# A change to a kernel

A Trainium2 kernel in raw Bass. Each change is traced through the code before it is run; then its result is given, and at the end why.

## The inputs

From the reference program:

~~~python
kernel_name = 'mk_adj_resnorm_d1_adj_1024_81715f'
_drawn_inputs = setup_inputs
def setup_inputs(seed: int = 0):
    np.random.seed(seed)
    _w = jnp.asarray
    def _rec_inputs():
        import jax
        import jax.numpy as jnp
        _gk = jax.random.key(seed)
        x = -0.0002422 + 1 * jax.random.normal(jax.random.fold_in(_gk, 1), (128, 64, 1024), jnp.float32)
        _a = jax.random.bernoulli(jax.random.fold_in(_gk, 2), 0.0625, (128, 64, 64))
        _a = jnp.logical_or(_a, jnp.swapaxes(_a, -1, -2))
        _a = jnp.logical_or(_a, jnp.eye(64, dtype=bool))
        adj = _a.astype(jnp.int32)
        return x, adj
    x, adj = _rec_inputs()
    def _L0_gnn_setup():
        import jax, jax.numpy as jnp
        import numpy as np
        IN_DIM = 1024
        OUT_DIM = 1024
        BATCH = 256
        NUM_OBJS = 100
        key = jax.random.key(seed)
        k1, k2, k3, k4, k5 = jax.random.split(key, 5)
        stdv = 1.0 / np.sqrt(OUT_DIM)
        feature = jax.random.normal(k1, (BATCH, NUM_OBJS, IN_DIM), dtype=jnp.float32)
        graph = jax.random.randint(k2, (BATCH, NUM_OBJS, NUM_OBJS), 0, 2, dtype=jnp.int32)
        weight = jax.random.uniform(k3, (IN_DIM, OUT_DIM), dtype=jnp.float32, minval=-stdv, maxval=stdv)
        wq = jax.random.uniform(k4, (IN_DIM, OUT_DIM), dtype=jnp.float32, minval=-stdv, maxval=stdv)
        wk = jax.random.uniform(k5, (IN_DIM, OUT_DIM), dtype=jnp.float32, minval=-stdv, maxval=stdv)
        return {'feature': feature, 'graph': graph, 'weight': weight, 'wq': wq, 'wk': wk}
    _L0_gnn_all = _L0_gnn_setup()
    _L0_gnn_in = {k: v for k, v in _L0_gnn_all.items() if k in ('weight', 'wq', 'wk', )}
    del _L0_gnn_all
    return {
        "x": x,
        "adj": adj,
        "L0_gnn_weight": _L0_gnn_in["weight"],
        "L0_gnn_wq": _L0_gnn_in["wq"],
        "L0_gnn_wk": _L0_gnn_in["wk"],
    }
def setup_inputs(seed=0):
    import zlib
    import numpy as np
    out = dict(_drawn_inputs(seed))
    spreads = {}
    factors = {}
    for name, (base, spread) in spreads.items():
        noise = np.random.default_rng([zlib.crc32(name.encode()), seed]).standard_normal(out[name].shape)
        drawn = base * np.exp(spread * noise) if base else spread * noise
        out[name] = jnp.asarray(drawn.astype(out[name].dtype))
    for name, factor in factors.items():
        out[name] = (out[name] * factor).astype(out[name].dtype)
    return out
~~~

## The kernel

This version passes the check below.

~~~python
import concourse.bass as bass
from concourse import mybir
from contextlib import ExitStack
P = 128
D = 1024
NODES = 64
ROWS = 8192
TILES = 4
GROUPS = ROWS // (TILES * P)
C = D // P
H = 512
EPS = 1e-5
BYTES = 4
def graph_attention_resnorm(nc: bass.Bass, x, x_t, adj_t, w_v, wq_t, wk_t, out):
    f32 = mybir.dt.float32
    f32r = mybir.dt.float32r
    i32 = mybir.dt.int32
    ALU = mybir.AluOpType
    ACT = mybir.ActivationFunctionType
    X = mybir.AxisListType.X
    ctx = ExitStack()
    with ctx:
        top = [(nc.sbuf_base + 31) // 32 * 32]
        def place(name, shape, dtype, at=None):
            size = BYTES
            for n in shape[1:]:
                size *= n
            offset = top[0] if at is None else at
            if at is None:
                top[0] += (size + 31) // 32 * 32
            return nc.alloc_sbuf_tensor_at(name, shape, dtype, offset=offset)
        KIB = 1024
        a0 = top[0]
        raw_wq = place("raw_wq", [P, 2, C, H], f32)
        raw_wk = place("raw_wk", [P, C, D], f32)
        m_hi = place("m_hi", [P, C, D], f32r, a0)
        m_lo = place("m_lo", [P, C, D], f32r, a0 + 32 * KIB)
        b0 = top[0]
        wk_hi = place("wk_hi", [P, C, D], f32r)
        wk_lo = place("wk_lo", [P, C, D], f32r)
        wv_hi = place("wv_hi", [P, C, D], f32r, b0)
        wv_lo = place("wv_lo", [P, C, D], f32r, b0 + 32 * KIB)
        c0 = top[0]
        wq_hi = place("wq_hi", [P, 2, C, H], f32r)
        wq_lo = place("wq_lo", [P, 2, C, H], f32r)
        xt_hi = place("xt_hi", [P, C, TILES * P], f32r, c0)
        yt = place("yt", [P, 2, TILES, 2, P], f32r, c0 + 16 * KIB)
        rows_a = place("rows_a", [P, D], f32, c0 + 24 * KIB)
        rows_b = place("rows_b", [P, D], f32, c0 + 28 * KIB)
        xt_lo = place("xt_lo", [P, C, TILES * P], f32r, c0 + 32 * KIB)
        v_split = place("v_split", [P, 2, 2, D], f32r, c0 + 48 * KIB)
        landing = place("landing", [P, 2, 4, P], f32)
        rows_c = place("rows_c", [P, D], f32)
        attn = place("attn", [P, TILES, 2, 2, NODES], f32r)
        gathered = place("gathered", [P, 2, D], f32)
        adj_int = place("adj_int", [P, TILES, NODES], i32)
        edge = place("edge", [P, TILES, NODES], f32)
        score = place("score", [P, TILES, NODES], f32)
        peak = place("peak", [P, TILES], f32)
        total = place("total", [P, TILES], f32)
        inv_total = place("inv_total", [P, TILES], f32)
        stats = place("stats", [P, TILES, 2, 6], f32)
        mean_var = place("mean_var", [P, TILES, 2], f32)
        var_eps = place("var_eps", [P, TILES], f32)
        rstd = place("rstd", [P, TILES], f32)
        minus_half = place("minus_half", [P, 1], f32)
        assert top[0] <= nc.sbuf_usable_end, (top[0], nc.sbuf_usable_end)
        ROWS_OF = [0, 1, 0, 2]
        rows = [rows_a, rows_b, rows_c]
        psum = ctx.enter_context(nc.psum_tensor("psum", [P, 8, H], f32))
        proj = [psum[:, 0, :], psum[:, 1, :]]
        score_sum = psum[:, 2:4, :].rearrange("p b (t n) -> p (b t) n", t=2)
        attended = [psum[:, 4 + 2 * b:6 + 2 * b, :].rearrange("p h n -> p (h n)") for b in range(2)]
        GRAPHS = [slice(0, NODES), slice(NODES, 2 * NODES)]
        def sem(name):
            return ctx.enter_context(nc.semaphore(name))
        raw_w_loaded = [sem(f"raw_w_loaded{n}") for n in range(4 * C)]
        w_hi_split, w_lo_split = sem("w_hi_split"), sem("w_lo_split")
        m_done, m_hi_ready, m_lo_ready = sem("m_done"), sem("m_hi_ready"), sem("m_lo_ready")
        landed = [sem(f"landed{n}") for n in range(2)]
        land_hi_split, land_lo_split = sem("land_hi_split"), sem("land_lo_split")
        y_done, y_hi_ready, y_lo_ready = sem("y_done"), sem("y_hi_ready"), sem("y_lo_ready")
        scores_done = sem("scores_done")
        xt_front_free = sem("xt_front_free")
        v_done, v_hi_ready, v_lo_ready = sem("v_done"), sem("v_hi_ready"), sem("v_lo_ready")
        attn_hi_ready, attn_ready = sem("attn_hi_ready"), sem("attn_ready")
        attended_done, gathered_ready = sem("attended_done"), sem("gathered_ready")
        residual_added = sem("residual_added")
        adj_loaded, edge_ready = sem("adj_loaded"), sem("edge_ready")
        scores_read = sem("scores_read")
        shifted, exp_done, softmax_step = sem("shifted"), sem("exp_done"), sem("softmax_step")
        stats_done, aggregated, var_ready = sem("stats_done"), sem("aggregated"), sem("var_ready")
        half_set, rstd_ready, normed = sem("half_set"), sem("rstd_ready"), sem("normed")
        rows_loaded = [sem(f"rows_loaded{n}") for n in range(3)]
        rows_stored = [sem(f"rows_stored{n}") for n in range(3)]
        def wait(eng, semaphore, count):
            if not isinstance(count, int) or count > 0:
                eng.wait_ge(semaphore, count)
        X0, W0 = 0, 2 * TILES
        X_PARTS = 2 * TILES
        def x_part(g, t, part):
            if isinstance(g, int) and g == 0:
                return X0 + 2 * t + part
            return g * X_PARTS + (2 * C + 2 * t + part)
        def rows_uses(g, t):
            return g * 2 + t // 2 if ROWS_OF[t] == 0 else g
        def land_count(g, t, part):
            if isinstance(g, int):
                return 16 * (x_part(g, t, part) // 2 + 1)
            return g * (16 * X_PARTS // 2) + 16 * (C + t + 1)
        def m_item(k):
            return 4 * (k // 8) + k % 4, k % 8 // 4
        W_PARTS = []
        for d in range(C):
            W_PARTS.append((raw_wq[:, 0, d, :], wq_hi[:, 0, d, :], wq_lo[:, 0, d, :], wq_t[0, d]))
            for h in range(2):
                o = slice(h * H, h * H + H)
                W_PARTS.append((raw_wk[:, d, o], wk_hi[:, d, o], wk_lo[:, d, o], wk_t[d, :, o]))
        for d in range(C):
            W_PARTS.append((raw_wq[:, 1, d, :], wq_hi[:, 1, d, :], wq_lo[:, 1, d, :], wq_t[1, d]))
        def every_group(eng, body):
            body(0, False, True)
            with eng.Fori(1, GROUPS - 1) as g:
                body(g, True, True)
            body(GROUPS - 1, True, False)
        block = ctx.enter_context(nc.Block())
        @block.sync
        def _(sp):
            def land(item, source):
                wait(sp, land_lo_split, item - 1)
                sp.dma_start(landing[:, item % 2, :, :].rearrange("p c n -> p (c n)"), source)\
                  .then_inc(landed[item % 2], 16)
            def land_x(g, t):
                for part in range(2):
                    wait(sp, land_lo_split, x_part(g, t, part) - 1)
                    sp.dma_start(landing[:, part, :, :], x_t[g, t, part]).then_inc(landed[part], 16)
            def load_rows(g, t):
                b = ROWS_OF[t]
                wait(sp, rows_stored[b], rows_uses(g, t) * 16)
                sp.dma_start(rows[b][:, :], x[g, t]).then_inc(rows_loaded[b], 16)
            def store_rows(g, t):
                b = ROWS_OF[t]
                wait(sp, normed, g * TILES + (t + 1))
                sp.dma_start(out[g, t], rows[b][:, :]).then_inc(rows_stored[b], 16)
            for n, (raw, _, _, source) in enumerate(W_PARTS):
                sp.dma_start(raw, source).then_inc(raw_w_loaded[n], 16)
            sp.dma_start(adj_int[:, :, :], adj_t[0]).then_inc(adj_loaded, 16)
            for t in range(TILES):
                land_x(0, t)
            for h in range(2):
                for c in range(C):
                    land(W0 + h * C + c, w_v[h, c])
            sp.wait_ge(m_done, 2 * C)
            def group(g, before, more):
                if more:
                    land_x(g + 1, 0)
                if before:
                    store_rows(g - 1, 2)
                    store_rows(g - 1, 3)
                for t in (0, 1, 3):
                    load_rows(g, t)
                if more:
                    land_x(g + 1, 1)
                    land_x(g + 1, 2)
                store_rows(g, 0)
                load_rows(g, 2)
                if more:
                    land_x(g + 1, 3)
                    sp.wait_ge(edge_ready, g + 1)
                    sp.dma_start(adj_int[:, :, :], adj_t[g + 1]).then_inc(adj_loaded, 16)
                store_rows(g, 1)
            every_group(sp, group)
            store_rows(GROUPS - 1, 2)
            store_rows(GROUPS - 1, 3)
            for b in range(3):
                sp.wait_ge(rows_stored[b], 16 * GROUPS * ROWS_OF.count(b))
        @block.tensor
        def _(pe):
            def passes(dst, left, right, first, last):
                nc.tensor.matmul(dst, left[0], right[0], start=first, stop=False)
                nc.tensor.matmul(dst, left[0], right[1], start=False, stop=False)
                return nc.tensor.matmul(dst, left[1], right[0], start=False, stop=last)
            def m_passes(k, d):
                i, h = m_item(k)
                q = slice(i % 4 * P, i % 4 * P + P)
                return passes(psum[:, k % 8, :], (wq_hi[:, i // 4, d, q], wq_lo[:, i // 4, d, q]),
                              (wk_hi[:, d, h * H:(h + 1) * H], wk_lo[:, d, h * H:(h + 1) * H]), d == 0, d == C - 1)
            for d in range(C):
                for k in range(8):
                    if k % 4 == 0:
                        pe.wait_ge(w_lo_split, 3 * d + 2 + k // 4)
                    last = m_passes(k, d)
                    if d == C - 1:
                        last.then_inc(m_done, 1)
            for k in range(8, 16):
                pe.wait_ge(m_lo_ready, k - 7)
                if k == 8:
                    pe.wait_ge(w_lo_split, 4 * C)
                for d in range(C):
                    last = m_passes(k, d)
                last.then_inc(m_done, 1)
            def y(g, oc):
                if oc < 2:
                    wait(pe, v_lo_ready, g * 8 + (oc - 1))
                else:
                    pe.wait_ge(y_lo_ready, g * 8 + (oc - 1))
                if isinstance(g, int) and g == 0 and oc in (0, 4):
                    pe.wait_ge(m_lo_ready, 12 if oc == 0 else 16)
                for c in range(C):
                    if oc == 0 and c % 4 == 0:
                        pe.wait_ge(land_lo_split, x_part(g, TILES - 1, c // 4) + 1)
                    o = slice(oc * P, oc * P + P)
                    last = passes(proj[oc % 2], (m_hi[:, c, o], m_lo[:, c, o]), (xt_hi[:, c, :], xt_lo[:, c, :]),
                                  c == 0, c == C - 1)
                last.then_inc(y_done, 1)
            def scores(g, oc):
                if oc == 0:
                    wait(pe, scores_read, g * 1)
                pe.wait_ge(y_lo_ready, g * 8 + (oc + 1))
                for t in range(TILES):
                    r = slice(t * P, t * P + P)
                    y_both = yt[:, oc % 2, t, :, :].rearrange("p s n -> p (s n)")
                    nc.tensor.matmul(score_sum[:, t, :], xt_hi[:, oc, r], y_both,
                                     start=(oc == 0 and t % 2 == 0), stop=False, skip_group_check=True)
                    last = nc.tensor.matmul(score_sum[:, t, :], xt_lo[:, oc, r], y_both,
                                            start=False, stop=(oc == C - 1 and t % 2 == 1), skip_group_check=True)
                last.then_inc(scores_done, 1)
            def v(g, t, h):
                if t == 0:
                    pe.wait_ge(y_lo_ready, g * 8 + (7 + h))
                else:
                    pe.wait_ge(v_lo_ready, g * 8 + (2 * t + h - 1))
                if isinstance(g, int) and g == 0 and t == 0:
                    pe.wait_ge(land_lo_split, W0 + C * (h + 1))
                r, o = slice(t * P, t * P + P), slice(h * H, h * H + H)
                for c in range(C):
                    last = passes(proj[h], (xt_hi[:, c, r], xt_lo[:, c, r]), (wv_hi[:, c, o], wv_lo[:, c, o]),
                                  c == 0, c == C - 1)
                    if h == 1 and c == 3:
                        last.then_inc(xt_front_free, 1)
                last.then_inc(v_done, 1)
            def attend(g, t):
                wait(pe, gathered_ready, g * 16 + 4 * t)
                if t == 0:
                    pe.wait_ge(attn_ready, g + 1)
                for h in range(2):
                    o = slice(h * H, h * H + H)
                    pe.wait_ge(v_lo_ready, g * 8 + (2 * t + h + 1))
                    for b in range(2):
                        last = nc.tensor.matmul(attended[b][:, o], attn[:, t, b, :, :].rearrange("p s n -> p (s n)"),
                                                v_split[:, t % 2, b, o], start=True, stop=True)
                    last.then_inc(attended_done, 1)
            def group(g, before, more):
                y(g, 0)
                y(g, 1)
                if before:
                    attend(g - 1, TILES - 1)
                scores(g, 0)
                for oc in range(2, C):
                    y(g, oc)
                    scores(g, oc - 1)
                v(g, 0, 0)
                scores(g, C - 1)
                v(g, 0, 1)
                for t in range(1, TILES):
                    v(g, t, 0)
                    if not more and t == TILES - 1:
                        attend(g, t - 1)
                        v(g, t, 1)
                    else:
                        v(g, t, 1)
                        attend(g, t - 1)
            every_group(pe, group)
            attend(GROUPS - 1, TILES - 1)
        @block.scalar
        def _(act):
            def high(dst, src):
                return nc.scalar.activation(dst, src, ACT.Copy)
            def m_high(k):
                i, h = m_item(k)
                act.wait_ge(m_done, k + 1)
                high(m_hi[:, i, h * H:(h + 1) * H], psum[:, k % 8, :]).then_inc(m_hi_ready, 1)
            def x_high(g, t, part):
                act.wait_ge(landed[part], land_count(g, t, part))
                high(xt_hi[:, 4 * part:4 * part + 4, t * P:t * P + P], landing[:, part, :, :])\
                    .then_inc(land_hi_split, 1)
            for n, (raw, w_hi, _, _) in enumerate(W_PARTS):
                act.wait_ge(raw_w_loaded[n], 16)
                high(w_hi, raw).then_inc(w_hi_split, 1)
            for k in range(8):
                m_high(k)
            for k in range(8, 16):
                x_high(0, (k - 8) // 2, k % 2)
                m_high(k)
            def wv_high(n):
                item = W0 + n
                act.wait_ge(landed[item % 2], 16 * (item // 2 + 1))
                high(wv_hi[:, n % C, n // C * H:(n // C + 1) * H],
                     landing[:, item % 2, :, :].rearrange("p c n -> p (c n)")).then_inc(land_hi_split, 1)
            def v_high(g, t, h):
                act.wait_ge(v_done, g * 8 + (2 * t + h + 1))
                if h == 0:
                    wait(act, attended_done, g * 8 + (2 * t - 2))
                for b, rows_b in enumerate(GRAPHS):
                    high(v_split[rows_b, t % 2, b, h * H:(h + 1) * H], proj[h][rows_b, :]).then_inc(v_hi_ready, 1)
            def gather(g, t):
                for h in range(2):
                    act.wait_ge(attended_done, g * 8 + (2 * t + h + 1))
                    o = slice(h * H, h * H + H)
                    for part in range(2):
                        wait(act, residual_added, g * 16 + (4 * t + 2 * h + part - 3))
                        for b in range(2):
                            last = nc.scalar.activation(gathered[GRAPHS[b], part, o], attended[b][GRAPHS[part], o],
                                                        ACT.Copy)
                        last.then_inc(gathered_ready, 1)
            def group(g, before, more):
                for oc in range(C):
                    act.wait_ge(y_done, g * 8 + (oc + 1))
                    wait(act, scores_done, g * 8 + (oc - 1))
                    high(yt[:, oc % 2, :, 0, :], proj[oc % 2].rearrange("p (t n) -> p t n", t=TILES))\
                        .then_inc(y_hi_ready, 1)
                    if not before:
                        wv_high(2 * oc)
                        wv_high(2 * oc + 1)
                    elif oc == 1:
                        gather(g - 1, TILES - 1)
                for t in range(TILES):
                    v_high(g, t, 0)
                    if more:
                        act.wait_ge(xt_front_free, g * TILES + (t + 1))
                        x_high(g + 1, t, 0)
                        act.wait_ge(v_done, g * 8 + (2 * t + 2))
                        x_high(g + 1, t, 1)
                    if not more and t == TILES - 1:
                        gather(g, t - 1)
                    v_high(g, t, 1)
                    if t == 0:
                        act.wait_ge(shifted, g + 1)
                        nc.scalar.activation(score[:, :, :], score[:, :, :], ACT.Exp).then_inc(exp_done, 1)
                    elif more or t < TILES - 1:
                        gather(g, t - 1)
            every_group(act, group)
            gather(GROUPS - 1, TILES - 1)
        @block.vector
        def _(dve):
            def low(dst, src, hi):
                return nc.vector.tensor_tensor(dst, src, hi.bitcast(f32), ALU.subtract)
            def m_low(k):
                i, h = m_item(k)
                o = slice(h * H, h * H + H)
                dve.wait_ge(m_hi_ready, k + 1)
                low(m_lo[:, i, o], psum[:, k % 8, :], m_hi[:, i, o]).then_inc(m_lo_ready, 1)
            def x_low(g, t, part):
                dve.wait_ge(land_hi_split, x_part(g, t, part) + 1)
                c, r = slice(4 * part, 4 * part + 4), slice(t * P, t * P + P)
                low(xt_lo[:, c, r], landing[:, part, :, :], xt_hi[:, c, r]).then_inc(land_lo_split, 1)
            for n, (raw, w_hi, w_lo, _) in enumerate(W_PARTS):
                dve.wait_ge(w_hi_split, n + 1)
                low(w_lo, raw, w_hi).then_inc(w_lo_split, 1)
            for k in range(8):
                m_low(k)
            for k in range(8, 16):
                x_low(0, (k - 8) // 2, k % 2)
                m_low(k)
            def wv_low(n):
                item = W0 + n
                o = slice(n // C * H, (n // C + 1) * H)
                dve.wait_ge(land_hi_split, item + 1)
                low(wv_lo[:, n % C, o], landing[:, item % 2, :, :].rearrange("p c n -> p (c n)"), wv_hi[:, n % C, o])\
                    .then_inc(land_lo_split, 1)
            def v_low(g, t, h):
                o = slice(h * H, h * H + H)
                for b in range(2):
                    dve.wait_ge(v_hi_ready, g * 16 + (4 * t + 2 * h + b + 1))
                    last = low(v_split[GRAPHS[1 - b], t % 2, b, o], proj[h][GRAPHS[b], :],
                               v_split[GRAPHS[b], t % 2, b, o])
                last.then_inc(v_lo_ready, 1)
            STEPS = 6
            def wide(column):
                return column.unsqueeze(2).to_broadcast([P, TILES, NODES])
            def step(g, n):
                dve.wait_ge(softmax_step, g * STEPS + n)
            def softmax_shift(g):
                dve.wait_ge(adj_loaded, g * 16 + 16)
                nc.vector.tensor_scalar(edge[:, :, :], adj_int[:, :, :], 0.0, None, ALU.not_equal)\
                    .then_inc(edge_ready, 1)
                dve.wait_ge(scores_done, g * 8 + 8)
                for s in GRAPHS:
                    last = nc.vector.tensor_copy(score[s, :, :], score_sum[s, :, P + s.start:P + s.stop])
                last.then_inc(softmax_step, 1)
                step(g, 1)
                for s in GRAPHS:
                    last = nc.vector.tensor_tensor(score[s, :, :], score_sum[s, :, s], score[s, :, :], ALU.add)
                last.then_inc(scores_read, 1)
                dve.wait_ge(scores_read, g + 1)
                dve.wait_ge(edge_ready, g + 1)
                flat = score[:, :, :].rearrange("p t n -> p (t n)")
                nc.vector.scalar_tensor_tensor(flat, flat, 0.0, edge[:, :, :].rearrange("p t n -> p (t n)"),
                                               ALU.max, ALU.mult).then_inc(softmax_step, 1)
                step(g, 2)
                nc.vector.reduce_max(peak[:, :], score[:, :, :], X).then_inc(softmax_step, 1)
                step(g, 3)
                nc.vector.tensor_tensor(score[:, :, :], score[:, :, :], wide(peak[:, :]), ALU.subtract)\
                    .then_inc(shifted, 1)
            def softmax_finish(g):
                dve.wait_ge(exp_done, g + 1)
                nc.vector.reduce_sum(total[:, :], score[:, :, :], X).then_inc(softmax_step, 1)
                step(g, 4)
                nc.vector.reciprocal(inv_total[:, :], total[:, :]).then_inc(softmax_step, 1)
                step(g, 5)
                nc.vector.tensor_tensor(score[:, :, :], score[:, :, :], wide(inv_total[:, :]), ALU.mult)\
                    .then_inc(softmax_step, 1)
                step(g, 6)
                wait(dve, attended_done, g * 8)
                for b in range(2):
                    for half in (b, 1 - b):
                        last = nc.vector.tensor_copy(attn[GRAPHS[half], :, b, 0, :], score[GRAPHS[b], :, :])
                last.then_inc(attn_hi_ready, 1)
                dve.wait_ge(attn_hi_ready, g + 1)
                for b in range(2):
                    for half in range(2):
                        last = low(attn[GRAPHS[half], :, b, 1, :], score[GRAPHS[b], :, :], attn[GRAPHS[b], :, b, 0, :])
                last.then_inc(attn_ready, 1)
            def residual(g, t):
                b = ROWS_OF[t]
                dve.wait_ge(rows_loaded[b], rows_uses(g, t) * 16 + 16)
                for h in range(2):
                    o = slice(h * H, h * H + H)
                    for part in range(2):
                        n = 4 * t + 2 * h + part + 1
                        dve.wait_ge(gathered_ready, g * 16 + n)
                        if part:
                            dve.wait_ge(residual_added, g * 16 + (n - 1))
                        nc.vector.tensor_tensor(rows[b][:, o], gathered[:, part, o], rows[b][:, o], ALU.add)\
                            .then_inc(residual_added, 1)
                    dve.wait_ge(residual_added, g * 16 + n)
                    nc.vector.bn_stats(stats[:, t, h, :], rows[b][:, o]).then_inc(stats_done, 2)
                dve.wait_ge(w_lo_split, 4 * C)
                dve.wait_ge(stats_done, g * 16 + n)
                nc.vector.bn_aggr(mean_var[:, t, :], stats[:, t, :, :].rearrange("p h s -> p (h s)"))\
                    .then_inc(aggregated, 1)
                dve.wait_ge(aggregated, g * TILES + (t + 1))
                nc.vector.tensor_scalar(var_eps[:, t:t + 1], mean_var[:, t, 1:2], EPS, None, ALU.add)\
                    .then_inc(var_ready, 1)
            def normalise(g, t):
                dve.wait_ge(rstd_ready, g * TILES + (t + 1))
                r = rows[ROWS_OF[t]]
                nc.vector.tensor_scalar(r[:, :], r[:, :], mean_var[:, t, 0:1], rstd[:, t:t + 1],
                                        ALU.subtract, ALU.mult).then_inc(normed, 1)
            def group(g, before, more):
                for oc in range(C):
                    dve.wait_ge(y_hi_ready, g * 8 + (oc + 1))
                    low(yt[:, oc % 2, :, 1, :], proj[oc % 2].rearrange("p (t n) -> p t n", t=TILES),
                        yt[:, oc % 2, :, 0, :]).then_inc(y_lo_ready, 1)
                    if not before:
                        wv_low(2 * oc)
                        wv_low(2 * oc + 1)
                    elif oc == 0:
                        normalise(g - 1, 2)
                    elif oc == 1:
                        residual(g - 1, 3)
                    elif oc == 2:
                        normalise(g - 1, 3)
                for t in range(TILES):
                    v_low(g, t, 0)
                    if t == 0:
                        softmax_shift(g)
                    if t >= 2:
                        normalise(g, t - 2)
                    if more:
                        x_low(g + 1, t, 0)
                        x_low(g + 1, t, 1)
                    early = not more and t == TILES - 1
                    if early:
                        residual(g, t - 1)
                    v_low(g, t, 1)
                    if t == 0:
                        softmax_finish(g)
                    elif not early:
                        residual(g, t - 1)
            every_group(dve, group)
            normalise(GROUPS - 1, 2)
            residual(GROUPS - 1, 3)
            normalise(GROUPS - 1, 3)
        @block.gpsimd
        def _(pool):
            nc.gpsimd.memset(minus_half[:, :], -0.5).then_inc(half_set, 1)
            pool.wait_ge(half_set, 1)
            def group(g, before, more):
                for t in range(TILES):
                    pool.wait_ge(var_ready, g * TILES + (t + 1))
                    nc.gpsimd.tensor_tensor(rstd[:, t:t + 1], var_eps[:, t:t + 1], minus_half[:, :], ALU.pow)\
                        .then_inc(rstd_ready, 1)
            every_group(pool, group)
def kernel(x, adj, L0_gnn_weight, L0_gnn_wq, L0_gnn_wk):
    import numpy as np
    import concourse.bacc as bacc
    from concourse.bass_utils import run_bass_kernel_spmd
    x = np.asarray(x)
    shape = x.shape
    x = np.ascontiguousarray(x).reshape(GROUPS, TILES, P, D)
    x_t = x.reshape(GROUPS, TILES, P, 2, 4, P).transpose(0, 1, 3, 5, 4, 2)
    adj_t = np.asarray(adj).reshape(GROUPS, TILES, 2, NODES, NODES).transpose(0, 2, 4, 1, 3)
    adj_t = adj_t.reshape(GROUPS, P, TILES, NODES)
    w_v = np.asarray(L0_gnn_weight).reshape(C, P, 2, H).transpose(2, 0, 1, 3)
    wq_t = np.asarray(L0_gnn_wq).T.reshape(C, P, 2, H).transpose(2, 0, 1, 3)
    wk_t = np.asarray(L0_gnn_wk).T.reshape(C, P, D)
    nc = bacc.Bacc("TRN2", target_bir_lowering=False, num_devices=1,
                   dynamic_dma_scratch_size=4096)
    arrays, args = {}, []
    for name, a in (("x", x), ("x_t", x_t), ("adj_t", adj_t), ("w_v", w_v), ("wq_t", wq_t), ("wk_t", wk_t)):
        a = np.ascontiguousarray(a)
        arrays[name] = a
        args.append(nc.dram_tensor(name, a.shape, mybir.dt.from_np(a.dtype), kind="ExternalInput").ap())
    out = nc.dram_tensor("out", (GROUPS, TILES, P, D), mybir.dt.float32, kind="ExternalOutput").ap()
    graph_attention_resnorm(nc, *args, out)
    got = run_bass_kernel_spmd(nc, [arrays], core_ids=[0])
    return got.results[0]["out"].reshape(shape)
~~~

## The check

Each version is built for the chip and then run in the instruction-level simulator with its race detector on. The run must end, and the outputs must be finite and agree with the reference within bounds. A version can fail by a data race, a semaphore race, a deadlock, NaN or inf, wrong values, a read of memory that it has not written, or a refusal by the build. The simulator fills memory that was never written with NaN and refuses most reads of bytes that still belong to an earlier tile.

## Change 1, to the kernel above

~~~diff
--- before.py
+++ after.py
@@ -43,11 +43,11 @@
         c0 = top[0]
         wq_hi = place("wq_hi", [P, 2, C, H], f32r)
         wq_lo = place("wq_lo", [P, 2, C, H], f32r)
-        xt_hi = place("xt_hi", [P, C, TILES * P], f32r, c0)
-        yt = place("yt", [P, 2, TILES, 2, P], f32r, c0 + 16 * KIB)
-        rows_a = place("rows_a", [P, D], f32, c0 + 24 * KIB)
-        rows_b = place("rows_b", [P, D], f32, c0 + 28 * KIB)
-        xt_lo = place("xt_lo", [P, C, TILES * P], f32r, c0 + 32 * KIB)
+        xt = place("xt", [P, 2, C, TILES * P], f32r, c0)
+        xt_hi, xt_lo = xt[:, 0, :, :], xt[:, 1, :, :]
+        yt = place("yt", [P, 2, TILES, 2, 2, NODES], f32r, c0 + 32 * KIB)
+        rows_a = place("rows_a", [P, D], f32, c0 + 40 * KIB)
+        rows_b = place("rows_b", [P, D], f32, c0 + 44 * KIB)
         v_split = place("v_split", [P, 2, 2, D], f32r, c0 + 48 * KIB)
         landing = place("landing", [P, 2, 4, P], f32)
         rows_c = place("rows_c", [P, D], f32)
@@ -56,6 +56,7 @@
         adj_int = place("adj_int", [P, TILES, NODES], i32)
         edge = place("edge", [P, TILES, NODES], f32)
         score = place("score", [P, TILES, NODES], f32)
+        score_far = place("score_far", [P, TILES, NODES], f32)
         peak = place("peak", [P, TILES], f32)
         total = place("total", [P, TILES], f32)
         inv_total = place("inv_total", [P, TILES], f32)
@@ -69,7 +70,7 @@
         rows = [rows_a, rows_b, rows_c]
         psum = ctx.enter_context(nc.psum_tensor("psum", [P, 8, H], f32))
         proj = [psum[:, 0, :], psum[:, 1, :]]
-        score_sum = psum[:, 2:4, :].rearrange("p b (t n) -> p (b t) n", t=2)
+        score_sum = psum[:, 2:4, :].rearrange("p k (t b s n) -> p (k t) b s n", t=2, b=2, s=2)
         attended = [psum[:, 4 + 2 * b:6 + 2 * b, :].rearrange("p h n -> p (h n)") for b in range(2)]
         GRAPHS = [slice(0, NODES), slice(NODES, 2 * NODES)]
         def sem(name):
@@ -109,7 +110,7 @@
                 return 16 * (x_part(g, t, part) // 2 + 1)
             return g * (16 * X_PARTS // 2) + 16 * (C + t + 1)
         def m_item(k):
-            return 4 * (k // 8) + k % 4, k % 8 // 4
+            return k % 8, k // 8
         W_PARTS = []
         for d in range(C):
             W_PARTS.append((raw_wq[:, 0, d, :], wq_hi[:, 0, d, :], wq_lo[:, 0, d, :], wq_t[0, d]))
@@ -182,9 +183,9 @@
                 return nc.tensor.matmul(dst, left[1], right[0], start=False, stop=last)
             def m_passes(k, d):
                 i, h = m_item(k)
-                q = slice(i % 4 * P, i % 4 * P + P)
-                return passes(psum[:, k % 8, :], (wq_hi[:, i // 4, d, q], wq_lo[:, i // 4, d, q]),
-                              (wk_hi[:, d, h * H:(h + 1) * H], wk_lo[:, d, h * H:(h + 1) * H]), d == 0, d == C - 1)
+                j = slice(i * P, i * P + P)
+                return passes(psum[:, k % 8, :], (wk_hi[:, d, j], wk_lo[:, d, j]),
+                              (wq_hi[:, h, d, :], wq_lo[:, h, d, :]), d == 0, d == C - 1)
             for d in range(C):
                 for k in range(8):
                     if k % 4 == 0:
@@ -205,7 +206,7 @@
                 else:
                     pe.wait_ge(y_lo_ready, g * 8 + (oc - 1))
                 if isinstance(g, int) and g == 0 and oc in (0, 4):
-                    pe.wait_ge(m_lo_ready, 12 if oc == 0 else 16)
+                    pe.wait_ge(m_lo_ready, 8 if oc == 0 else 16)
                 for c in range(C):
                     if oc == 0 and c % 4 == 0:
                         pe.wait_ge(land_lo_split, x_part(g, TILES - 1, c // 4) + 1)
@@ -218,12 +219,14 @@
                     wait(pe, scores_read, g * 1)
                 pe.wait_ge(y_lo_ready, g * 8 + (oc + 1))
                 for t in range(TILES):
-                    r = slice(t * P, t * P + P)
-                    y_both = yt[:, oc % 2, t, :, :].rearrange("p s n -> p (s n)")
-                    nc.tensor.matmul(score_sum[:, t, :], xt_hi[:, oc, r], y_both,
-                                     start=(oc == 0 and t % 2 == 0), stop=False, skip_group_check=True)
-                    last = nc.tensor.matmul(score_sum[:, t, :], xt_lo[:, oc, r], y_both,
-                                            start=False, stop=(oc == C - 1 and t % 2 == 1), skip_group_check=True)
+                    for b in range(2):
+                        r = slice(t * P + b * NODES, t * P + (b + 1) * NODES)
+                        last = nc.tensor.matmul(score_sum[:, t, b, :, :],
+                                                yt[:, oc % 2, t, b, :, :].rearrange("p s n -> p (s n)"),
+                                                xt[:, :, oc, r],
+                                                start=(oc == 0 and t % 2 == 0 and b == 0),
+                                                stop=(oc == C - 1 and t % 2 == 1 and b == 1),
+                                                skip_group_check=True)
                 last.then_inc(scores_done, 1)
             def v(g, t, h):
                 if t == 0:
@@ -317,8 +320,8 @@
                 for oc in range(C):
                     act.wait_ge(y_done, g * 8 + (oc + 1))
                     wait(act, scores_done, g * 8 + (oc - 1))
-                    high(yt[:, oc % 2, :, 0, :], proj[oc % 2].rearrange("p (t n) -> p t n", t=TILES))\
-                        .then_inc(y_hi_ready, 1)
+                    high(yt[:, oc % 2, :, :, 0, :].rearrange("p t b n -> p (t b) n"),
+                         proj[oc % 2].rearrange("p (t n) -> p t n", n=NODES)).then_inc(y_hi_ready, 1)
                     if not before:
                         wv_high(2 * oc)
                         wv_high(2 * oc + 1)
@@ -375,7 +378,7 @@
                     last = low(v_split[GRAPHS[1 - b], t % 2, b, o], proj[h][GRAPHS[b], :],
                                v_split[GRAPHS[b], t % 2, b, o])
                 last.then_inc(v_lo_ready, 1)
-            STEPS = 6
+            STEPS = 7
             def wide(column):
                 return column.unsqueeze(2).to_broadcast([P, TILES, NODES])
             def step(g, n):
@@ -385,32 +388,41 @@
                 nc.vector.tensor_scalar(edge[:, :, :], adj_int[:, :, :], 0.0, None, ALU.not_equal)\
                     .then_inc(edge_ready, 1)
                 dve.wait_ge(scores_done, g * 8 + 8)
-                for s in GRAPHS:
-                    last = nc.vector.tensor_copy(score[s, :, :], score_sum[s, :, P + s.start:P + s.stop])
+                for b in range(2):
+                    far = GRAPHS[1 - b]
+                    nc.vector.tensor_copy(score[GRAPHS[b], :, :], score_sum[far, :, b, 0, :])
+                    last = nc.vector.tensor_copy(score_far[GRAPHS[b], :, :], score_sum[far, :, b, 1, :])
                 last.then_inc(softmax_step, 1)
                 step(g, 1)
-                for s in GRAPHS:
-                    last = nc.vector.tensor_tensor(score[s, :, :], score_sum[s, :, s], score[s, :, :], ALU.add)
-                last.then_inc(scores_read, 1)
+                for s in range(2):
+                    into = (score, score_far)[s]
+                    for b in range(2):
+                        near = GRAPHS[b]
+                        last = nc.vector.tensor_tensor(into[near, :, :], score_sum[near, :, b, s, :],
+                                                       into[near, :, :], ALU.add)
+                last.then_inc(softmax_step, 1)
+                step(g, 2)
+                nc.vector.tensor_tensor(score[:, :, :], score[:, :, :], score_far[:, :, :], ALU.add)\
+                    .then_inc(scores_read, 1)
                 dve.wait_ge(scores_read, g + 1)
                 dve.wait_ge(edge_ready, g + 1)
                 flat = score[:, :, :].rearrange("p t n -> p (t n)")
                 nc.vector.scalar_tensor_tensor(flat, flat, 0.0, edge[:, :, :].rearrange("p t n -> p (t n)"),
                                                ALU.max, ALU.mult).then_inc(softmax_step, 1)
-                step(g, 2)
+                step(g, 3)
                 nc.vector.reduce_max(peak[:, :], score[:, :, :], X).then_inc(softmax_step, 1)
-                step(g, 3)
+                step(g, 4)
                 nc.vector.tensor_tensor(score[:, :, :], score[:, :, :], wide(peak[:, :]), ALU.subtract)\
                     .then_inc(shifted, 1)
             def softmax_finish(g):
                 dve.wait_ge(exp_done, g + 1)
                 nc.vector.reduce_sum(total[:, :], score[:, :, :], X).then_inc(softmax_step, 1)
-                step(g, 4)
+                step(g, 5)
                 nc.vector.reciprocal(inv_total[:, :], total[:, :]).then_inc(softmax_step, 1)
-                step(g, 5)
+                step(g, 6)
                 nc.vector.tensor_tensor(score[:, :, :], score[:, :, :], wide(inv_total[:, :]), ALU.mult)\
                     .then_inc(softmax_step, 1)
-                step(g, 6)
+                step(g, 7)
                 wait(dve, attended_done, g * 8)
                 for b in range(2):
                     for half in (b, 1 - b):
@@ -450,8 +462,9 @@
             def group(g, before, more):
                 for oc in range(C):
                     dve.wait_ge(y_hi_ready, g * 8 + (oc + 1))
-                    low(yt[:, oc % 2, :, 1, :], proj[oc % 2].rearrange("p (t n) -> p t n", t=TILES),
-                        yt[:, oc % 2, :, 0, :]).then_inc(y_lo_ready, 1)
+                    low(yt[:, oc % 2, :, :, 1, :].rearrange("p t b n -> p (t b) n"),
+                        proj[oc % 2].rearrange("p (t n) -> p t n", n=NODES),
+                        yt[:, oc % 2, :, :, 0, :].rearrange("p t b n -> p (t b) n")).then_inc(y_lo_ready, 1)
                     if not before:
                         wv_low(2 * oc)
                         wv_low(2 * oc + 1)
~~~

### Trace

1. The hunks in order.
 - Layout: `xt_hi` and `xt_lo` become halves of one 32 KiB `xt` at c0; `yt` moves to c0+32K, `rows_a` to +40K and `rows_b` to +44K.
 - `score_far` is added, 1 KiB.
 - `score_sum` becomes a 5-D view of banks 2 and 3.
 - `m_item(k)` becomes (k % 8, k // 8).
 - `m_passes` swaps operands: `wk` slice j is stationary, `wq` half h is moving.
 - `y` at g=0, oc=0 waits for `m_lo_ready` 8 instead of 12.
 - `scores` uses one matmul per (t, b), with `yt` stationary and `xt[:, :, oc, r]` moving.
 - ACT and DVE write `yt` through a (t b) n view.
 - `STEPS` becomes 7; `softmax_shift` sums four quarters.

2. Space. The regions at a0, b0 and c0 take 192 KiB. landing 4, rows_c 4, attn 4, gathered 8, adj_int 1, edge 1, score 1 and score_far 1 add 24 KiB, which makes 221184 bytes. The small tiles are peak, total and inv_total 96, stats 192, mean_var 32, var_eps 32, rstd 32 and minus_half 32, together 416. The sum is 221600. By the Trainium skill's SBUF page, trn2 has 224 KiB = 229376 active; less the 4096 scratch that the kernel asks for, 225280. That leaves 3680 bytes less what else lies below `sbuf_base`, whose value is not printed. Nothing printed shows an overflow.

3. Algebra. Does the operand swap still give the same scores? The old M[i,j] was sum_o Wq[i,o] Wk[j,o], y was xM, and the score had key m on partitions and query n along the free dim. The new product is M'[j,i], and y' is [i, m] = sum_j M[i,j] x[m,j]. `scores` gives out[m, n] = sum_i y'[i,m] x[n,i]. Key is still on partitions and query still free, so the `adj_t` layout still fits.

4. Score matmul shapes. `yt[:, oc % 2, t, b, :, :]` is 128 contiguous columns (hi 64, lo 64). `xt[:, :, oc, r]` is [P, 2, 64], and the output is 128 fp32 columns. t=0 and t=1 lie in bank 2, t=2 and t=3 in bank 3. `start` is set at oc=0 for (t=0, b=0) and (t=2, b=0). It clears the bank's bits, and the other three regions find clear bits and overwrite, which is the PSUM page's first idiom for disjoint columns. All four hi/lo products then accumulate over oc=0..7.

5. Score read-out. For b=0, `score[0:64]` takes partitions 64..127 at s=0 (y lo × x hi), and `score_far[0:64]` takes s=1. Step 1 is waited for, and partitions 0..63 are added to both. Step 2 is waited for, and the two are added. All four products are included, and `score_far` is written on all 128 partitions before it is read. Increments of `softmax_step` per group: copies, adds, relu/mask, max, sum, reciprocal, mult = 7, equal to `STEPS`. `scores_read` still comes after all PSUM reads.

6. M waits. For d, k=0..3 use `wk` columns 0..511, item 3d+1, with a wait of 3d+2. k=4..7 use item 3d+2, with a wait of 3d+3. `wq` half 0 is item 3d. d=7 needs 23 and 24. For k=8..15, PE waits for `w_lo_split` 32. `y(0, 0..3)` reads columns 0..511 of every c, which are items k=0..7 with h=0, so `m_lo_ready` 8 is enough; oc=4 waits for 16. These counts agree.

7. Aliases in the c0 region. `wq_hi` half 0 is c0..+16K and half 1 is +16K..+32K; `wq_lo` half 0 is +32K..+48K and half 1 is +48K..+64K. Before, `xt_hi` lay on `wq_hi` half 0 and `xt_lo` on `wq_lo` half 0, both finished at k=7. Now `xt[:, 1]`, which is `xt_lo`, lies at +16K..+32K, on `wq_hi` half 1. Who reads that half, and when? `m_passes(k, d)` with h = k // 8 reads `wq_hi[:, 1, d, :]` for k=8..15.

8. Writer against that reader. DVE runs, for k=8, `x_low(0, 0, 0)` and then `m_low(8)`. `x_low` waits for `land_hi_split` 1. ACT increments that in `x_high(0, 0, 0)`, after `m_high(7)`, hence after `m_done` 8 and `landed[0]` 16. No wait requires `m_done` 9 or more. The write is `xt_lo[:, 0:4, 0:128]`: at c=0, bytes +16K..+16K+512, which is `wq_hi[:, 1, 0, 0:128]`. PE at k=8 has waited for `m_lo_ready` 1 and `w_lo_split` 32 and reads the same bytes in its d=0 pass.

9. Does something later close it? `m_low(8)` waits for `m_hi_ready` 9, so from k=9 on `x_low` comes after item 8 is done. But at k=9, `x_low(0, 0, 1)` writes c=4..7 of that half while PE items 9..15 may have yet to read them. At k=15, `x_low(0, 3, 1)` writes `xt_lo[:, 4:8, 384:512]` while PE item 15 may be reading d=4..7. Items 9 to 15 certainly read a half already overwritten with x data, since `m_low(8)` follows `x_low` in DVE order and `m_low` never precedes it. The suspicion stands: the accesses are unordered, and the values would be spoiled as well.

10. The `xt_hi` side. `x_high(0, ...)` writes +0..+16K, `wq_hi` half 0, after `m_done` 8, by which time PE has finished k=0..7. Ordered. `yt`, `rows_a` and `rows_b` lie on `wq_lo` half 0, also finished by then; SP loads rows after `m_done` 16. Ordered.

11. Aliases in the a0 region under the new `m_item`. `m_hi` lies over `raw_wq`: i=0..3 on half 0, i=4..7 on half 1 (a0+16K). `m_high(4)` now writes `m_hi[:, 4, 0:512]`, which is `raw_wq[:, 1, 0, :]`. DVE reads that source in `low(w_lo, raw, w_hi)` for n=24, ending in `w_lo_split` 25. ACT waits only for `m_done` 5, which PE reaches after `w_lo_split` 24. Nothing makes ACT wait for 25, so this pair is unordered too. Before the change, k=0..7 stayed in i=0..3, and k=8 came behind `w_lo_split` 32.

12. Weighing. Score algebra, step counts and PSUM starts hold. Two reuses of memory lost their order: ACT `m_high(4..7)` against DVE's last splits from `raw_wq` half 1, and DVE `x_low(0, ...)` against PE reads of `wq_hi` half 1. Both are in the prologue, before any output exists, and no semaphore closes either. Wrong values would follow from the second, but the race detector should meet the unordered accesses first. The forecast is a data race.

Verdict before the run: it fails with a data race (chance of passing: 3 in 100).

### Result

The version failed with a data race.

~~~text
RaceCondition: Single-core race (core 0)
WRITE(m_hi_51) without proper synchronization with prior op READ(raw_wq_49) which is DVE instruction #25, but this WRITE is only synchronized with DVE instructions through #24.
Prior Instruction I-2994 : DVE TensorTensor wait:S[w_hi_split]>=25 out=[dt.float32r@wq_lo_58_set+4096:[[8192, 128], [1, 512]]] in=[dt.float32@raw_wq_49_set+4096:[[8192, 128], [1, 512]], dt.float32@wq_hi_57_set+4096:[[8192, 128], [1, 512]]] op=AluOpType.subtract  update:S[w_lo_split]++1
Current Instruction I-2409 : ACT Activation wait:S[m_done]>=5 out=[dt.float32r@m_hi_51_set+4096:[[8192, 128], [1, 512]]] in=[dt.float32@psum_set+2048:[[4096, 128], [1, 512]], 0, 1, 0] func=ActivationFunctionType.Copy  update:S[m_hi_ready]++1
~~~

## Trying a fix

Step 11 found it: I-2409 is `m_high(4)`, `m_done` 5; DVE #25 reads `raw_wq` at `w_hi_split` 25, n=24. ACT must wait for `w_lo_split` 32. Steps 8 and 9's `x_low` fault needs the x splits after M item 15, on ACT and DVE.

~~~diff
--- before.py
+++ after.py
@@ -283,4 +283,6 @@
                 i, h = m_item(k)
                 act.wait_ge(m_done, k + 1)
+                if k == 4:
+                    act.wait_ge(w_lo_split, 4 * C)
                 high(m_hi[:, i, h * H:(h + 1) * H], psum[:, k % 8, :]).then_inc(m_hi_ready, 1)
             def x_high(g, t, part):
@@ -294,6 +296,7 @@
                 m_high(k)
             for k in range(8, 16):
+                m_high(k)
+            for k in range(8, 16):
                 x_high(0, (k - 8) // 2, k % 2)
-                m_high(k)
             def wv_high(n):
                 item = W0 + n
@@ -364,6 +367,7 @@
                 m_low(k)
             for k in range(8, 16):
+                m_low(k)
+            for k in range(8, 16):
                 x_low(0, (k - 8) // 2, k % 2)
-                m_low(k)
             def wv_low(n):
                 item = W0 + n
~~~

`w_lo_split` 32 covers every read of `raw_wq` before `m_high(4)`. `m_low(15)` waits through `m_hi_ready` 16 for `m_done` 16, so each later `x_low` follows PE's last read of `wq_hi`. Both engines keep matching orders, and M needs no x landing, so no deadlock appears. `y(0, 0)` waits for `land_lo_split` 7, now after `m_low(15)` has read its PSUM bank. Counts and space stay unchanged; an unseen fault in the new score matmuls remains the risk. Chance of passing: 88 in 100.

The patched version passed the check.

The run passed, with both orders in place; the patched version was not run on a chip. The patch cures both faults and keeps every line of the change. It gives up splitting x between M items 8 to 15, and `w_lo_split` 32 is more than `m_high(4)` alone needs, which is 25; `m_high(7)`, behind the same wait, needs 31. With `wq_hi` and `wq_lo` left where they are, placing `xt_lo` over `wq_lo` half 0 instead would also clear `wq_hi` half 1, but it would split `xt`, whose two adjacent halves `scores` reads as one operand, and `yt` and the rows would have to move.

## Why change 1 failed

The deciding rule comes from the code and the message: bytes that one engine reuses after another has read them need a wait that covers the other's last read. Before the change k=4..7 had i=0..3, inside `raw_wq` half 0. The first i=4 item was k=8, whose `m_done` follows PE's wait for `w_lo_split` 32.

The same rule governs `xt_lo` over `wq_hi` half 1, whose last reader is PE item 15. Before the change `xt_lo` lay on `wq_lo` half 0, which PE had finished at `m_done` 8.

The Trainium skill's overview ("Trainium Architecture — The Big Picture") says engines synchronize only through semaphores, so a chip with a late DVE would subtract from overwritten weights. Whether it does is timing, not run.

The trace in hindsight. The forecast was right. Step 11 decided it.

Step 9 is false in "Items 9 to 15 certainly read a half already overwritten". PE item k waits for `m_lo_ready` k-7, so item 9 needs 2 and item 15 needs 8, given by `m_low(7)`, which precedes `x_low(0, 0, 0)`. PE may finish all of them first; the overlap is possible, not certain. Its "the values would be spoiled as well" and step 12's "Wrong values would follow from the second" repeat it.

The second fault itself stands in the failing version's code, though the message does not report it. The patched version lacks it, because its `x_low` calls follow `m_low(15)`.

To carry over. When a change renumbers work items or regroups buffers placed over older ones, recompute for each item which old bytes it lands on, and, where another engine reads those bytes, check that a wait, direct or through a chain of waits, covers its last read.
